# A change to a kernel

A Trainium2 kernel in raw Bass. Each change is traced through the code before it is run; then its result is given, and at the end why.

## The inputs

From the reference program:

~~~python
kernel_name = 'mk_xattn_ffn_d1_seqx_r4_10a197'
~~~

The reference program's inputs, by name, type and shape:

~~~text
x: float32 [16, 112, 256]
ctx_1024: float32 [16, 375, 256]
L0_xattn_w_sim: float32 [768]
L0_xattn_b_sim: float32 [1]
L0_xattn_W_qv: float32 [1024, 256]
L0_xattn_b_qv: float32 [256]
L0_ffn_ln1_w: float32 [4, 256]
L0_ffn_ln2_w: float32 [4, 256]
L0_ffn_wq: float32 [4, 256, 1024]
L0_ffn_wk: float32 [4, 256, 256]
L0_ffn_wv: float32 [4, 256, 256]
L0_ffn_wo: float32 [4, 1024, 256]
L0_ffn_wr: float32 [4, 256, 8]
L0_ffn_wg: float32 [4, 8, 256, 512]
L0_ffn_wu: float32 [4, 8, 256, 512]
L0_ffn_wd: float32 [4, 8, 512, 256]
~~~

## The kernel

This version passes the check below. Parts that the changes do not touch are left out, as marked.

~~~python
from contextlib import ExitStack
import concourse.bass as bass
from concourse import mybir
ALU = mybir.AluOpType
ACT = mybir.ActivationFunctionType
AX_X = mybir.AxisListType.X
F32 = mybir.dt.float32
BF16 = mybir.dt.bfloat16
U32 = mybir.dt.uint32
I32 = mybir.dt.int32
B, S, D = 16, 112, 256
CTX = 375
CR = 125
CB = CTX // CR
L, NH, NKV, HD = 4, 16, 4, 64
FF, E, TOPK = 512, 8, 2
KD = D // 128
GB = 4
GN = GB * S
# ... lines 20 to 22 left out
LEAD = 5
LOADS = 5
SLOT = 128
DECS = 5
PARTS = ((0, 9), (9, 16))
PN = max(z - a for a, z in PARTS)
WHOLE = -(-(PARTS[0][1] * S * TOPK - E * (SLOT - 1)) // SLOT)
NT = B * S * TOPK // SLOT + E - 1
TILES = ((NT + 1) // 2, NT // 2)
FIRST = PARTS[0][1] * S * TOPK // SLOT + E
NK = NT - E
MA = PARTS[0][1] * S // SLOT
MB = ((B - PARTS[0][1]) * S + SLOT - 1) // SLOT
HROWS = NT * SLOT
# ... lines 37 to 80 left out
class Steps:
    def __init__(self, engine, sem, base):
        self.engine, self.sem, self.base, self.n = engine, sem, base, 0
    def __call__(self, instruction):
        self.n += 1
        instruction.then_inc(self.sem, 1)
        self.engine.wait_ge(self.sem, self.base + self.n)
def xattn_ffn(nc, x, ctx_1024, w_sim, b_sim, W_qv, b_qv, ln1_w, ln2_w, wq, wk, wv, wo, wr, wg, wu, wd, const, out):
    with ExitStack() as stack:
        def sb(name, shape, dt=F32):
            return stack.enter_context(nc.sbuf_tensor(name, shape, dt))
        def sem(name):
            return stack.enter_context(nc.semaphore(name))
        sorted_x = nc.dram_tensor("sorted_x", [HROWS, DX], F32, kind="Internal").ap()
        sorted_y = nc.dram_tensor("sorted_y", [HROWS, D], F32, kind="Internal").ap()
        res_d = nc.dram_tensor("res_d", [S, B, D], F32, kind="Internal").ap()
        arena = sb("arena", [128, 3 * E * KD * FF])
        wg_s = arena[:, 0:8192]
        wu_s = arena[:, 8192:16384]
        wd_s = arena[:, 16384:24576]
        at = [0]
        def part(width, p=128):
            at[0] += width
            assert at[0] <= 24576
            return arena[0:p, at[0] - width:at[0]]
        dec = [part(CB * D, CR).rearrange("p (c d) -> p c d", c=CB) for _ in range(DECS)]
# ... lines 107 to 113 left out
        attnT = part(CB * S, CR).rearrange("p (c i) -> p c i", c=CB)
# ... lines 115 to 130 left out
        y_in = sb("y_in", [S, 2, TOPK, D])
        xnT = sb("xnT", [128, 2, KD, TN])
        QKW = 12 * TN
        qk = sb("qk", [128, 2 * QKW])
        q_flat = [qk[:, c * QKW:c * QKW + 8 * TN] for c in range(2)]
        qT = [q.rearrange("p (n t) -> p n t", n=8) for q in q_flat]
        k_flat = [qk[:, c * QKW + 8 * TN:(c + 1) * QKW] for c in range(2)]
        keys = [k.rearrange("p (j x t) -> p j x t", j=2, x=2) for k in k_flat]
        raw = qk[:, 0:KD * (NH + NKV) * HD].rearrange("p (k n) -> p k n", k=KD)
        xe = [sb(f"xe{u}", [128, DX])[:, :] for u in range(2)]
        res_l = qk[0:S, 0:B * D].rearrange("p (b d) -> p b d", b=B)
        v_s = sb("v_s", [S, GB, NKV * HD])
        parena = sb("parena", [128, NH * S])
# ... lines 144 to 149 stand in the diff
        hidT = tarena[:, 512:1024].rearrange("p (c t) -> p c t", c=4)
        ye = [tarena[:, 1024 + 256 * u:1280 + 256 * u] for u in range(2)]
        oT = sb("oT", [128, 2, GN])
        rope = [sb(f"rope{i}", [128, GN]) for i in range(2)]
        xn1 = sb("xn1", [S, 2, D])
        x2T = sb("x2T", [128, KD, S])
        cst = sb("cst", [128, C_END])
        ident = cst[:, C_ID:C_ID + 128]
        ident_b = sb("ident_b", [S, S], BF16)
        causal_b = sb("causal_b", [S, S], BF16)
        low_b = sb("low_b", [S, S], BF16)
        ones_b = sb("ones_b", [S, S], BF16)
        ln1T = sb("ln1T", [128, L + 1, KD])
        ln2T = sb("ln2T", [128, L, KD])
        wr_s = sb("wr_s", [128, L, KD, E])
# ... lines 165 to 170 left out
        route = sb("route", [S, (4 * PN * TOPK + 1) * E + PN * TOPK])
# ... lines 172 to 174 left out
        hot_all, jump_all, mask_all = (route_part(PN * TOPK * E) for _ in range(3))
        rank_all = route_part((PN * TOPK + 1) * E)
        idxf_all = route_part(PN * TOPK)
        oh_b = [sb(f"oh_b{h}", [S, (z - a) * TOPK + 2, E], BF16) for h, (a, z) in enumerate(PARTS)]
# ... lines 179 to 182 left out
        posf = sb("posf", [S, PN * TOPK])
        posn = sb("posn", [S, PN * TOPK], U32)
        pos = sb("pos", [S, B, TOPK], U32)
        pos_x = sb("pos_x", [S, B, TOPK], U32)
        wts = sb("wts", [S, B, TOPK])
# ... lines 188 to 197 left out
        g_tmp = sb("g_tmp", [S, GB + PN])
        ms1, r1 = sb("ms1", [S, GB]), sb("r1", [S, GB])
        ms2, r2 = sb("ms2", [S, B]), sb("r2", [S, PN])
        xsq = sb("xsq", [S, 2, D], BF16)
        mix_b = sb("mix", [S, D])[:, :]
        ps = stack.enter_context(nc.psum_tensor("ps", [128, 8, 512], F32))
        ld_const, ld_const2, ld_xw, ld_ln = sem("ld_const"), sem("ld_const2"), sem("ld_xw"), sem("ld_ln")
        ld_dec = [sem(f"ld_dec{i}") for i in range(DECS)]
        ld_x = [sem(f"ld_x{i}") for i in range(4)]
        ld_wq = sem("ld_wq")
        ld_wo, ld_wv, ld_mw, ld_raw, aw_ready = (sem(n) for n in ("ld_wo", "ld_wv", "ld_mw", "ld_raw", "aw_ready"))
        ld_xe = [sem(f"ld_xe{i}") for i in range(2)]
# ... lines 210 to 215 stand in the diff
        sim_done, max_ready, exp_done, rec_ready, attn_ready, aT_done, aT_ready, hq_done, hq_ready = (sem(n) for n in (
            "sim_done", "max_ready", "exp_done", "rec_ready", "attn_ready", "aT_done", "aT_ready", "hq_done", "hq_ready"))
        bt_top, bt_exp, bt_row, bt_col, hc_ready, wm_ready = (sem(n) for n in (
            "bt_top", "bt_exp", "bt_row", "bt_col", "hc_ready", "wm_ready"))
        eh_ready, xb_ready, p_done, r_ready, x_ready = (sem(n) for n in ("eh_ready", "xb_ready", "p_done", "r_ready", "x_ready"))
        p_v, p_qk, p_sc, p_pt, p_ot, p_wo, p_t2, p_lg, p_t1, p_rt = (sem(n) for n in (
            "p_v", "p_qk", "p_sc", "p_pt", "p_ot", "p_wo", "p_t2", "p_lg", "p_t1", "p_rt"))
        a_key, a_v, a_exp, a_pt, a_ot, a_sq1, a_xn1, a_t1, a_sq2, a_t2, a_rt = (sem(n) for n in (
            "a_key", "a_v", "a_exp", "a_pt", "a_ot", "a_sq1", "a_xn1", "a_t1", "a_sq2", "a_t2", "a_rt"))
        d_rope, d_max, d_norm, d_wo, d_lg, d_x, d_yr, d_oh, d_rt, d_pos, d_te, d_out, d_gate = (sem(n) for n in (
            "d_rope", "d_max", "d_norm", "d_wo", "d_lg", "d_x", "d_yr", "d_oh", "d_rt", "d_pos", "d_te", "d_out", "d_gate"))
        m_tx, m_g, m_u, m_th, m_dn, moe_done = (sem(n) for n in ("m_tx", "m_g", "m_u", "m_th", "m_dn", "moe_done"))
        m_xT, m_tanh, m_hT = (sem(n) for n in ("m_xT", "m_tanh", "m_hT"))
        m_r, m_h, m_y = (sem(n) for n in ("m_r", "m_h", "m_y"))
        dv, dm, dx, passed = sem("dv"), sem("dm"), sem("dx"), sem("passed")
        g_eps, g_r1, g_r2, g_rope = (sem(n) for n in ("g_eps", "g_r1", "g_r2", "g_rope"))
        var_ready, factors_ready = ([sem(f"{n}{i}") for i in ("e", "o")] for n in ("var", "factors"))
        ZP = 112
        zero = tarena[0:ZP, 0:5 * DX].rearrange("p (r d) -> p r d", r=5)
        rows = ZP * 5
        ZERO_STORES = HROWS // rows
        assert HROWS % rows == 0
        block = stack.enter_context(nc.Block())
        def bc(ap, axis, shape):
            return ap.unsqueeze(axis).to_broadcast(shape)
# ... lines 241 to 243 left out
            return 2 * p if b else 2 - 2 * p
        def heads(b, p):
            n = score_bank(b, p)
            return ps[0:S, n:n + 2, 0:GN].rearrange("q n (h k) -> q n h k", k=S)
        @block.sync
        def _(sp):
            sp.dma_start(cst[:, 0:C_HEAD], const[:, 0:C_HEAD]).then_inc(ld_const, 16)
            def load_x(n):
                b0, b1 = X_PIECES[n]
                sp.dma_start(x_sb[:, b0:b1, 0:D], x[b0:b1].rearrange("b s d -> s b d")).then_inc(ld_x[n], 16)
            def load_dec(b):
                if b >= DECS:
# ... lines 256 to 267 stand in the diff
            sp.dma_start(bqv, b_qv.rearrange("(a d) -> a d", a=1).to_broadcast([S, D])).then_inc(ld_wq, 16)
            sp.dma_start(wqv, W_qv.rearrange("(f p k) n -> p f k n", f=4, k=KD)).then_inc(ld_wq, 16)
            load_dec(4)
            load_x(3)
            sp.dma_start(cst[:, C_HEAD:C_END], const[:, C_HEAD:C_END]).then_inc(ld_const2, 16)
            sp.dma_start(ln1T[:, 0:L, :], ln1_w.rearrange("l (p k) -> p l k", k=KD)).then_inc(ld_ln, 16)
            sp.dma_start(ln1T[:, L, :], ln1_w[0].rearrange("(p k) -> p k", k=KD)).then_inc(ld_ln, 16)
            sp.dma_start(ln2T[:, :, :], ln2_w.rearrange("l (p k) -> p l k", k=KD)).then_inc(ld_ln, 16)
            sp.dma_start(wr_s[:, :, :, :], wr.rearrange("l (p k) e -> p l k e", k=KD)).then_inc(ld_ln, 16)
            def layer_of(a, l):
                return a[l] if isinstance(l, int) else a[bass.ds(l, 1)].rearrange("a r c -> (a r) c")
            def raw_weights(l):
# ... lines 280 to 287 left out
            def expert_weights(l):
                for e in range(E):
                    sp.wait_ge(p_wo, l * B + e + 1)
                    for w, s, k in ((wg, wg_s, KD), (wu, wu_s, KD), (wd, wd_s, 4)):
                        src = w[l] if isinstance(l, int) else w[bass.ds(l, 1)].rearrange("a e r c -> (a e) r c")
# ... lines 293 to 295 left out
            load_dec(5)
            load_dec(6)
            raw_weights(0)
            load_dec(7)
            load_dec(8)
            value_weights(0)
            for piece in range(4):
                load_dec(9 + piece)
                out_weights(0, piece)
            for b in range(13, B):
                load_dec(b)
            sp.wait_ge(st_zero, ZERO_STORES * 16)
            for u in range(2):
                sp.dma_start(sorted_y[u:u + 1, :], zero[u:u + 1, 0, 0:D]).then_inc(st_ye[u], 16)
# ... lines 310 to 312 left out
            def layer_io(l, last):
                sp.wait_ge(st_res, 16)
                sp.wait_ge(moe_done, l + 1)
                expert_weights(l)
                if not last:
                    sp.wait_ge(p_sc, l * 32 + 4 * (NP - 2) + 4)
                    raw_weights(l + 1)
                def load_tile(T, u, peeled=False):
                    if not peeled:
                        sp.wait_ge(m_r, l * NT + T - 1)
                        alone(sp)
                    sp.dma_start(xe[u], sorted_x[bass.ds((NT - 1) * SLOT - T * SLOT, SLOT), :]).then_inc(ld_xe[u], 16)
                def store_tile(T, u):
# ... lines 326 to 333 stand in the diff
                        sp.wait_ge(p_wo, (l + 1) * B)
                    if last:
                        gs = slice(GB * piece, GB * piece + GB)
                        sp.dma_start(res_l[:, gs, :], res_d[:, gs, :]).then_inc(ld_res, 16)
                    else:
                        out_weights(l + 1, piece)
                sp.wait_ge(scattered[0], (l + 1) * 16 * PARTS[0][1] * TOPK)
                load_tile(0, 0, True)
                load_tile(1, 1, True)
                if not last:
                    sp.wait_ge(p_v, l * NP + NP)
                    value_weights(l + 1)
# ... lines 346 to 351 left out
                            store_tile(i * 2 + u - 1, 1 - u)
                pair(0, first=True, pieces=True)
                pair(1, pieces=True)
                for i in range(2, WHOLE // 2 - 1):
                    pair(i)
                sp.wait_ge(scattered[1], (l + 1) * 16 * (B - PARTS[0][1]) * TOPK)
                alone(sp)
                with sp.Fori(WHOLE // 2 - 1, NT // 2 - 1) as i:
                    pair(i)
                load_tile(NT - 1, 0)
                for T in range(NT - 4, NT):
                    store_tile(T, T % 2)
# ... lines 364 to 374 stand in the diff
            pool.memset(pos[:, :, :], 0).then_inc(z_ready, 1)
            for h in range(2):
                pool.memset(oh_b[h][:, :, :], 0.0).then_inc(z_ready, 1)
            pool.memset(wts[:, :, :], 0.0).then_inc(z_ready, 1)
            pool.memset(x_sb[:, :, D:DX], 0.0).then_inc(z_ready, 1)
            pool.wait_ge(z_ready, 6)
            ZERO_FROM = B - ZERO_STORES
            assert ZERO_FROM >= 0
            eps = Steps(pool, g_eps, 0)
            def norm_factors(out, var, at=0):
                width = var.shape[-1]
# ... lines 386 to 388 left out
            def row_factors(b, out):
                pool.wait_ge(var_ready[out], b + 1)
                eps(norm_factors(rstd[out][:, b:b + 1], moments[out][:, b, 1:2], GB))
                pool.tensor_scalar(shift[out][:, b:b + 1], moments[out][:, b, 0:1], rstd[out][:, b:b + 1], -1.0,
                                   ALU.mult, ALU.mult).then_inc(factors_ready[out], 1)
            def product(b):
# ... lines 395 to 397 left out
                pool.tensor_tensor(ehT[:, b % 4, :, :], encT[:, b % 8, :, :], hqT[:, b % 4, :, :], ALU.mult).then_inc(eh_ready, 1)
# ... lines 399 to 415 left out
            def gather(l, b):
# ... lines 417 to 419 left out
                for k in range(TOPK):
                    pool.indirect_dma_start(
                        out=y_in[:, b % 2, k, :], out_offset=None,
                        in_=sorted_y[0:2, :] if l == 0 else sorted_y[0:FIRST * SLOT, :] if b < PARTS[0][1] else sorted_y,
                        in_offset=bass.IndirectOffsetOnAxis(ap=pos[:, b, k:k + 1], axis=0)).then_inc(gathered[b % 2], 16)
# ... lines 425 to 428 left out
            def out_factors(l, h):
                a, z = PARTS[h]
                pool.wait_ge(a_sq2, l * B + z)
                norm_factors(r2[:, 0:z - a], ms2[:, a:z], GB).then_inc(g_r2, 1)
# ... lines 433 to 436 left out
            def stored(l, tiles):
                for u in range(2):
                    pool.wait_ge(st_ye[u], (l - 1) * 16 * TILES[u] + (tiles + 1 - u) // 2 * 16 + 16)
            SOONER = (3, 7)
            def attention(l):
                for b in range(B):
# ... lines 443 to 445 left out
                    if b + LEAD + 1 < B:
                        if b + LEAD + 1 == PARTS[0][1]:
                            stored(l, NT)
                        gather(l, b + LEAD + 1)
# ... lines 450 to 456 left out
                    if b == PARTS[0][1]:
                        out_factors(l, 0)
            def scatter(h, b):
                for k in range(TOPK):
                    pool.indirect_dma_start(
                        out=sorted_x if h == 0 else sorted_x[0:HROWS - WHOLE * SLOT, :],
                        out_offset=bass.IndirectOffsetOnAxis(ap=pos_x[:, b, k:k + 1], axis=0),
                        in_=x_sb[:, b, :], in_offset=None).then_inc(scattered[h], 16)
# ... lines 465 to 470 left out
            def move_rows(l):
                scatter_first(l, SOONER[1], PARTS[0][1])
# ... lines 473 to 475 left out
                for b in range(*PARTS[1]):
                    scatter(1, b)
            def ahead(l):
                stored(l, FIRST)
# ... lines 480 to 488 left out
            for i in range(-4, B + 4):
# ... lines 490 to 505 left out
                if ZERO_FROM <= i < B:
                    n = i - ZERO_FROM
                    pool.dma_start(sorted_x[rows * n:rows * n + rows, :].rearrange("(r p) d -> p r d", p=ZP), zero).then_inc(st_zero, 16)
                if i == HEAD_STEP - 4:
                    arrange_weights(1)
            for u in range(2):
                pool.wait_ge(st_ye[u], 16)
            gather(0, 5)
            for l in range(L - 1):
                attention(l)
                move_rows(l)
                arrange_weights(l + 2)
                ahead(l + 1)
# ... lines 519 to 528 stand in the diff
            def turn(b):
                pe.wait_ge(ld_dec[b % DECS], (b // DECS + 1) * 16)
                for k in range(KD):
                    for c in range(CB):
                        last = pe.transpose(ps[:, k, c * CR:c * CR + CR],
                                            dec[b % DECS][:, c, :].rearrange("p (m k) -> p k m", k=KD)[:, k], ident[0:CR, 0:CR])
                    last.then_inc(xT_done, 1)
                pe.wait_ge(enc_ready, b + 1)
                for k in range(KD):
                    last = pe.transpose(ps[:, 2, k * S:k * S + S],
                                        enc[:, b, :].rearrange("p (m k) -> p k m", k=KD)[:, k], ident[0:S, 0:S])
                last.then_inc(xT_done, 1)
            def similar(b):
                pe.wait_ge(decT_ready, 2 * b + 2)
                pe.wait_ge(e3_ready, b + 1)
                for k in range(KD):
                    last = pe.matmul(ps[0:S, 3, 0:CTX], e3T[:, k, :], decT[:, k, :], start=(k == 0), stop=(k == KD - 1))
                last.then_inc(sim_done, 1)
            def batt_rows(m):
                pe.wait_ge(max_ready, 4 * m + 4)
                return pe.transpose(ps[0:2, 4, BT_ROW:BT_ROW + S], simmax[:, 2 * m:2 * m + 2], ident[0:S, 0:S])
            def batt_columns(m):
                pe.wait_ge(bt_row, m + 1)
                if m:
                    pe.wait_ge(hc_ready, m)
                return pe.transpose(ps[0:S, 4, BT_COL:BT_COL + 2], batt_row, ident[0:2, 0:2])
            def contexts(m):
                pe.wait_ge(bt_col, m + 1)
                for j in range(2):
                    for k in range(KD):
# ... lines 559 to 562 left out
            def turn_attn(b):
                pe.wait_ge(attn_ready, b + 1)
                for c in range(CB):
                    last = pe.transpose(ps[0:CR, 4, c * S:c * S + S], attn[b % 2][:, c * CR:c * CR + CR], ident[0:S, 0:S])
                last.then_inc(aT_done, 1)
            def attend(b):
# ... lines 569 to 571 left out
                for k in range(KD):
                    for c in range(CB):
                        last = pe.matmul(ps[:, 5, k * S:k * S + S],
                                         dec[b % DECS][:, c, :].rearrange("p (m k) -> p k m", k=KD)[:, k],
# ... lines 576 to 625 left out
            def layer(l, last_layer):
# ... lines 627 to 665 left out
                def count_rows(h, bank):
                    pe.wait_ge(d_oh, l * 2 + h + 1)
                    N = (PARTS[h][1] - PARTS[h][0]) * TOPK
# ... lines 669 to 675 left out
                wr_l = wr_s[:, bass.ds(l, 1), :, :].rearrange("p a k e -> p (a k) e")
# ... lines 677 to 684 left out
                def up(T, u, e, w, bank, done):
                    for k in range(KD):
                        last = pe.matmul(ps[:, bank, :], xeT[u][:, k, :], w[:, bass.ds(e * 1024 + k * 512, 512)],
# ... lines 688 to 697 left out
                def down(T, u, e):
# ... lines 699 to 701 left out
                    for c in range(4):
                        last = pe.matmul(ps[:, 6, u * D:u * D + D], hidT[:, c, :], wd_s[:, bass.ds(e * 1024 + c * D, D)],
                                         start=(c == 0), stop=(c == 3))
                    last.then_inc(m_dn, 1)
                def expert_of(T):
                    return pe.value_load(tile_e[0:1, bass.ds(T, 1)], min_val=0, max_val=E - 1)
# ... lines 708 to 832 left out
                with pe.Fori(WHOLE // 2, AHEAD // 2) as i:
                    pair(i)
                for T in range(AHEAD, NT):
                    tile(T, T % 2, (T + 1) // 2 + 1, early=not last_layer, end=(T == NT - 1))
                if not last_layer:
                    scores(l + 1, 0, 0)
                turn_hidden(NT - 1, 0)
                if not last_layer:
                    scores(l + 1, 0, 1)
                down(NT - 1, 0, expert_of(NT - 1))
            for i in range(-2, B):
                if i + 1 >= 0 and i + 1 < B:
# ... lines 845 to 852 stand in the diff
                            contexts(i // 2 - 1)
                        batt_rows(i // 2)
# ... lines 855 to 860 stand in the diff
                    for k in range(KD):
                        norm_turn(0, 0, k, 7, k * TN)
                if i == HEAD_STEP:
                    pe.wait_ge(aw_ready, 1)
                    pe.wait_ge(a_t1, 2)
                if i >= HEAD_STEP:
                    if i > HEAD_STEP:
                        pe.wait_ge(d_rope, i - HEAD_STEP)
                    heads_of(0, 0, i - HEAD_STEP, 7)
                if i >= 0:
                    attend(i)
            contexts(NP - 1).then_inc(aT_done, 1)
# ... lines 873 to 886 left out
            for l in range(L):
                layer(l, l == L - 1)
        @block.scalar
        def _(act):
# ... lines 891 to 904 left out
            def normalise(b, out):
                act.wait_ge(factors_ready[out], b + 1)
                src, dst, done = (res[:, b, :], x_sb[:, b, 0:D], x_ready) if out else (x_sb[:, b, 0:D], enc[:, b, :], enc_ready)
                act.activation(dst, src, ACT.Identity, bias=shift[out][:, b:b + 1], scale=rstd[out][:, b:b + 1]).then_inc(done, 1)
            def exponents_x(b):
                act.wait_ge(max_ready, 2 * b + 1)
                act.activation(attn[b % 2][:, 0:CTX], ps[0:S, 3, 0:CTX], ACT.Exp, bias=row_neg[:, b:b + 1],
                               accum_out=row_sum[:, b:b + 1]).then_inc(exp_done, 1)
            def copy_turned(b):
                for k in range(KD):
                    act.wait_ge(xT_done, 3 * b + k + 1)
                    act.activation(decT[:, k, :], ps[:, k, 0:CTX], ACT.Copy).then_inc(decT_ready, 1)
                act.wait_ge(xT_done, 3 * b + 3)
                act.activation(encT[:, b % 8, :, :], ps[:, 2, 0:KD * S].rearrange("p (k i) -> p k i", k=KD),
                               ACT.Copy).then_inc(encT_ready, 1)
            def scale_attn(b):
                act.wait_ge(rec_ready, b + 1)
                act.activation(attn[b % 2][:, 0:CTX], attn[b % 2][:, 0:CTX], ACT.Copy, scale=row_rec[:, b:b + 1]).then_inc(attn_ready, 1)
            def copy_attn(b):
                act.wait_ge(aT_done, b + 1)
                act.activation(attnT, ps[0:CR, 4, 0:CB * S].rearrange("p (c i) -> p c i", c=CB), ACT.Copy).then_inc(aT_ready, 1)
# ... lines 926 to 944 left out
            def copy_in(l, g, k, bank, at, turned=2):
# ... lines 946 to 948 left out
                scale = ln1T[:, l, k:k + 1] if isinstance(l, int) else ln1T[:, bass.ds(l, 1), k]
# ... lines 950 to 967 left out
            def layer(l, last_layer):
# ... lines 969 to 980 left out
                def copy_out(b):
                    act.wait_ge(p_t2, l * B + b + 1)
                    alone(act)
                    for k in range(KD):
                        last = act.activation(x2T[:, k, :], ps[:, 7, k * S:k * S + S], ACT.Copy,
                                              scale=ln2T[:, bass.ds(l, 1), k])
                    last.then_inc(a_t2, 1)
                def gate_exponents(h):
                    act.wait_ge(d_gate, l * 2 + h + 1)
                    n = PARTS[h][1] - PARTS[h][0]
                    act.activation(gate[:, 1, 0:n], gate[:, 0, 0:n], ACT.Exp).then_inc(a_rt, 1)
                def copy_tile(T, u, bank=5):
                    act.wait_ge(m_tx, l * NT + T + 1)
                    alone(act)
                    for k in range(KD):
                        last = act.activation(xeT[u][:, k, :], ps[:, bank, k * SLOT:k * SLOT + SLOT], ACT.Copy,
                                              scale=ln2T[:, bass.ds(l, 1), k])
# ... lines 998 to 1009 left out
                def iteration(b):
# ... lines 1011 to 1017 left out
                    if b + LEAD - 1 < B:
                        square_in(l, b + LEAD - 1)
# ... lines 1020 to 1086 left out
                copy_outputs(B - 1, 1)
                copy_hidden(0)
                tile(1, 1, first=True)
                tile(2, 0)
                tile(3, 1)
                gate_exponents(1)
                with act.Fori(2, AHEAD // 2) as i:
                    tile(i * 2, 0)
                    tile(i * 2 + 1, 1)
                for T in range(AHEAD, NT):
                    tile(T, T % 2, ahead=not last_layer, end=(T == NT - 1))
                copy_hidden(NT - 1)
# ... lines 1099 to 1104 stand in the diff
                if i >= 1 and i % 2:
# ... lines 1106 to 1125 stand in the diff
                    square_in(0, 0, True)
                    square_in(0, 1, True)
                if i == HEAD_STEP - 2:
                    norm_in(0, 0)
                if i == HEAD_STEP - 1:
                    act.wait_ge(ld_ln, 64)
                    for k in range(KD):
                        copy_in(0, 0, k, 7, k * TN)
                if i == HEAD_STEP + 1:
                    spread_keys(0, 0)
                    square_in(0, 2, True)
                    square_in(0, 3, True)
# ... lines 1138 to 1140 left out
            normalise(B - 4, 1)
# ... lines 1142 to 1145 left out
            normalise(B - 3, 1)
            exponents(0, 0, 0)
            normalise(B - 2, 1)
            exponents(0, 0, 1)
            normalise(B - 1, 1)
            for l in range(L):
                layer(l, l == L - 1)
        @block.vector
        def _(dve):
# ... lines 1155 to 1162 left out
            def row_stats(b):
                for n, (b0, b1) in enumerate(X_PIECES):
                    if b == b0:
                        dve.wait_ge(ld_x[n], 16)
                spread_of(x_sb[:, b, 0:D], b, 0)
            def row_max(b):
                dve.wait_ge(sim_done, b + 1)
                step(dve.tensor_reduce(row_top[:, b:b + 1], ps[0:S, 3, 0:CTX], AX_X, ALU.max))
                dve.tensor_scalar(row_neg[:, b:b + 1], row_top[:, b:b + 1], -1.0, None, ALU.mult).then_inc(max_ready, 1)
                dve.scalar_tensor_tensor(out=simmax[:, b:b + 1], in0=row_top[:, b:b + 1], scalar=bsim[:, :],
                                         in1=simrow[:, b:b + 1], op0=ALU.add, op1=ALU.add).then_inc(max_ready, 1)
            def scale_batt(m):
                dve.wait_ge(bt_exp, m + 1)
                step(dve.reciprocal(batt_rec[:, m:m + 1], batt_sum[:, m:m + 1]))
                dve.tensor_scalar(batt_row, batt_row, batt_rec[:, m:m + 1], None, ALU.mult).then_inc(bt_row, 1)
            def mix_weights(b):
# ... lines 1179 to 1184 left out
                for k in range(KD):
                    last = dve.scalar_tensor_tensor(out=wmix[:, b % 2, k, :], in0=wqv[:, 6 + k, :], scalar=hcT[:, b, k:k + 1],
                                                    in1=wqv[:, k, :], op0=ALU.mult, op1=ALU.add)
                last.then_inc(wm_ready, 1)
            def reciprocals(b):
                dve.wait_ge(exp_done, b + 1)
                dve.reciprocal(row_rec[:, b:b + 1], row_sum[:, b:b + 1]).then_inc(rec_ready, 1)
            def row_weights(b):
                if b == 0:
                    dve.wait_ge(ld_xw, 16 * 3)
                dve.wait_ge(enc_ready, b + 1)
                step(dve.scalar_tensor_tensor(out=scratch, in0=enc[:, b, :], scalar=1.0, in1=w1row, op0=ALU.mult, op1=ALU.mult,
                                              accum_out=simrow[:, b:b + 1]))
            def weigh_rows(b):
                dve.wait_ge(encT_ready, b + 1)
                for k in range(KD):
                    last = dve.tensor_scalar(e3T[:, k, :], encT[:, b % 8, k, :], wsT[:, 2, k:k + 1],
                                             wsT[:, 1, k:k + 1], ALU.mult, ALU.add)
                last.then_inc(e3_ready, 1)
            def batt_max(m):
                dve.wait_ge(aT_ready, 2 * m + 1)
                if m:
                    dve.wait_ge(hc_ready, m)
                step(dve.tensor_reduce(batt_top[:, m:m + 1], ps[0:2, 4, BT_ROW:BT_ROW + S], AX_X, ALU.max))
                dve.tensor_scalar(batt_neg[:, m:m + 1], batt_top[:, m:m + 1], -1.0, None, ALU.mult).then_inc(bt_top, 1)
            def add_rows(b):
                dve.wait_ge(p_done, b + 1)
                dve.wait_ge(xb_ready, b + 1)
                dve.tensor_tensor(res[:, b, :], ps[0:S, 6, 0:D], res[:, b, :], ALU.add).then_inc(r_ready, 1)
# ... lines 1214 to 1222 stand in the diff
                step(dve.tensor_tensor(x_sb[:, b, 0:D], x_sb[:, b, 0:D], mix_b, ALU.add))
            def rows_in(step, l, b):
                combine(step, l, b)
                dve.tensor_scalar(x_sb[:, b, 0:D], x_sb[:, b, 0:D], CLIP, -CLIP, ALU.min, ALU.max).then_inc(d_x, 1)
            def rotate(step, l, g, m, bank, between=None):
                dve.wait_ge(p_qk, l * 40 + g * LOADS + m + 1)
                out_c = k_flat[g % 2][:, 0:GN] if m == 0 else q_flat[g % 2][:, (m - 1) * GN:m * GN]
                src = ps[:, bank, 0:GN].rearrange("p (b t) -> p b t", b=GB)
                s = rope[m % 2][:, :].rearrange("p (b t) -> p b t", b=GB)
                dve.tensor_tensor(out_c.rearrange("p (b t) -> p b t", b=GB), src,
                                  bc(cst[:, C_COS:C_COS + S], 1, [128, GB, S]), ALU.mult)
                if m == 0 and not (isinstance(l, int) and l == 0 and g == 0):
# ... lines 1235 to 1239 left out
                for a, z in ((0, 64), (64, 0)):
                    ins = dve.tensor_tensor(s[a:a + 64], src[z:z + 64],
                                            bc(cst[a:a + 64, C_SIN:C_SIN + S], 1, [64, GB, S]), ALU.mult)
                if m == 0:
                    if between and g > 1:
                        ins.then_inc(step.sem, 1)
                        step.n += 1
                        between(2 * g - 3)
                        dve.wait_ge(step.sem, step.base + step.n)
                    else:
                        step(ins)
                    ins = dve.tensor_tensor(rope[0][:, :], out_c, rope[0][:, :], ALU.add)
                ins.then_inc(d_rope, 1)
            def maxima(step, l, b, p):
                dve.wait_ge(p_sc, l * 32 + 2 * b + p + 1)
                hs = slice(8 * p, 8 * p + 8)
                step(dve.tensor_reduce(rmax[:, hs].rearrange("p (n h) -> p n h", n=2), heads(b, p), AX_X, ALU.max))
                dve.tensor_scalar(nmax[:, b % 2, hs], rmax[:, hs], -SCALE, None, ALU.mult).then_inc(d_max, 1)
            def layer(l, last_layer):
                step = Steps(dve, dv, DVE_LEAD + l * DVE_LAYER)
                def scale_probs(b, p):
                    dve.wait_ge(a_exp, l * 32 + 2 * b + p + 1)
                    hs = slice(8 * p, 8 * p + 8)
                    step(dve.reciprocal(rrec[:, hs], rsum[:, b % 2, hs]))
                    dve.tensor_tensor(prob[:, hs, :], prob[:, hs, :], bc(rrec[:, hs], 2, [S, 8, S]),
                                      ALU.mult).then_inc(d_norm, 1)
# ... lines 1266 to 1278 left out
                def choose(h):
                    b0, b1 = PARTS[h]
                    n, N, hs = b1 - b0, (b1 - b0) * TOPK, slice(b0, b1)
                    hot = hot_all[:, 0:N * E].rearrange("p (a e) -> p a e", e=E)
                    idxf = idxf_all[:, 0:N]
                    step(dve.tensor_copy(idxf.rearrange("p (b k) -> p b k", k=TOPK), idx[:, hs, 0:TOPK]))
# ... lines 1285 to 1287 left out
                def factors(h):
                    b0, b1 = PARTS[h]
                    n, hs = b1 - b0, slice(b0, b1)
# ... lines 1291 to 1293 left out
                    step(dve.tensor_scalar(x_sb[:, hs, D + 1], r2[:, 0:n], 0.5, None, ALU.mult))
                    step(dve.tensor_tensor(x_sb[:, hs, D + 2], r2[:, 0:n], x_sb[:, hs, D + 1], ALU.mult))
                    dve.tensor_tensor(gate[:, 0, 0:n], gate[:, 0, 0:n], r2[:, 0:n], ALU.mult).then_inc(d_gate, 1)
                def running(out, values):
                    step(dve.tensor_tensor(tri[:, :, :], bc(values, 1, [S, E, E]),
                                           cst[0:S, C_TRI:C_END].rearrange("p (a e) -> p a e", e=E), ALU.mult))
# ... lines 1300 to 1302 left out
                def copy_ranks(h, bank):
                    N = (PARTS[h][1] - PARTS[h][0]) * TOPK
# ... lines 1305 to 1307 left out
                def tiles_of_first():
                    N = PARTS[0][1] * TOPK
# ... lines 1310 to 1312 left out
                def starts_of_first():
                    N = PARTS[0][1] * TOPK
# ... lines 1315 to 1321 left out
                    step(dve.tensor_scalar(whole[:, :], whole[:, :], float(SLOT), None, ALU.mult))
                    step(dve.tensor_tensor(over[:, :], total, whole[:, :], ALU.subtract))
                    step(dve.scalar_tensor_tensor(out=first[:, :], in0=ends[:, 0, :], scalar=float(SLOT), in1=whole[:, :],
                                                  op0=ALU.mult, op1=ALU.subtract))
                    step(dve.tensor_tensor(jump[:, :], cst[0:S, C_G:C_G + E], whole[:, :], ALU.subtract))
                    step(dve.tensor_tensor(jump[:, :], jump[:, :], first[:, :], ALU.subtract))
                def place_first(part):
                    N = PARTS[0][1] * TOPK
# ... lines 1330 to 1339 left out
                    step(dve.tensor_scalar(far, rank, float(WHOLE * SLOT), float(E * SLOT), ALU.is_ge, ALU.mult))
                    step(dve.tensor_tensor(far, far, spread(jump[:, :], N), ALU.subtract))
                    step(dve.tensor_tensor(far, far, mask, ALU.mult))
                def tiles_of_second():
                    N = (PARTS[1][1] - PARTS[1][0]) * TOPK
# ... lines 1345 to 1352 left out
                    step(dve.scalar_tensor_tensor(out=jump[:, :], in0=jump[:, :], scalar=float(SLOT), in1=cst[0:S, C_G:C_G + E],
                                                  op0=ALU.mult, op1=ALU.subtract))
                    step(dve.tensor_scalar(jump[:, :], jump[:, :], float((E - 1) * SLOT), None, ALU.add))
                def place_second():
                    N = (PARTS[1][1] - PARTS[1][0]) * TOPK
# ... lines 1358 to 1360 left out
                    step(dve.tensor_tensor(far, far, spread(jump[:, :], N), ALU.mult))
# ... lines 1362 to 1364 left out
                def experts_of_later():
# ... lines 1366 to 1369 left out
                    step(dve.tensor_scalar(tew[:, :], tes[:, :], float(E), float(E), ALU.is_ge, ALU.mult))
                    step(dve.tensor_tensor(tes[:, :], tes[:, :], tew[:, :], ALU.subtract))
                    dve.tensor_scalar(tile_e[:, WHOLE + E:NT], tes[:, :], float(E - 1), None, ALU.min).then_inc(d_te, 1)
                def places(h, rank):
                    b0, b1 = PARTS[h]
                    N = (b1 - b0) * TOPK
                    hot = hot_all[:, 0:N * E].rearrange("p (a e) -> p a e", e=E)
                    y, x = (t[:, b0:b1, :].rearrange("p b k -> p (b k)") for t in (pos, pos_x))
                    step(dve.tensor_tensor(rank, rank, hot, ALU.mult))
# ... lines 1379 to 1381 left out
                    step(dve.tensor_scalar(posn[:, 0:N], posn[:, 0:N], 2.0, float((NT - 1) * SLOT), ALU.mult, ALU.add))
                    dve.tensor_tensor(x, posn[:, 0:N], y, ALU.subtract).then_inc(d_pos, 1)
                def gates(h):
                    b0, b1 = PARTS[h]
                    n, hs = b1 - b0, slice(b0, b1)
                    dve.wait_ge(a_rt, l * 2 + h + 1)
                    step(dve.tensor_scalar(gate[:, 0, 0:n], gate[:, 1, 0:n], 1.0, None, ALU.add))
                    step(dve.reciprocal(wts[:, hs, 0], gate[:, 0, 0:n]))
                    step(dve.tensor_tensor(wts[:, hs, 1], wts[:, hs, 0], gate[:, 1, 0:n], ALU.mult))
                for b in range(B):
# ... lines 1392 to 1425 left out
                    if b + LEAD < B:
                        rows_in(step, l, b + LEAD)
# ... lines 1428 to 1437 left out
                def hidden(T, u):
                    inner = Steps(dve, dm, l * NT + T)
                    dve.wait_ge(m_tanh, l * NT + T + 1)
                    inner(dve.scalar_tensor_tensor(out=th, in0=th, scalar=1.0, in1=ps[:, 2 * u, :], op0=ALU.add, op1=ALU.mult))
                    dve.wait_ge(m_u, l * NT + T + 1)
                    dve.scalar_tensor_tensor(out=hid[u], in0=th, scalar=er[:, u, 1:2], in1=ps[:, 2 * u + 1, :],
                                             op0=ALU.mult, op1=ALU.mult).then_inc(m_h, 1)
# ... lines 1445 to 1448 left out
                def finish(b):
                    combine(step, L, b)
                    step(dve.tensor_scalar(x_sb[:, b, 0:D], x_sb[:, b, 0:D], CLIP, -CLIP, ALU.min, ALU.max))
                    if b % GB == 0:
                        dve.wait_ge(ld_res, 16 * (b // GB + 1))
                    dve.tensor_tensor(x_sb[:, b, 0:D], x_sb[:, b, 0:D], res_l[:, b, :], ALU.add).then_inc(d_out, 1)
                def early(T):
# ... lines 1456 to 1458 left out
                    if at < LEAD:
# ... lines 1460 to 1501 left out
                copy_result(NT - 1, 0, NT // 2 + 1)
                if last_layer:
                    for b in range(NT - 2 - AHEAD, B):
                        finish(b)
                else:
                    dve.wait_ge(m_y, (l + 1) * NT)
                    dve.sem_inc(moe_done, 1)
                    assert step.n == DVE_LAYER, step.n
            def startup():
                dve.wait_ge(ld_const2, 16)
                dve.wait_ge(z_ready, 6)
# ... lines 1513 to 1531 stand in the diff
                    add_rows(i - 3)
                if i == HEAD_STEP - 1:
                    startup()
                if i >= HEAD_STEP:
                    rotate(turns, 0, 0, i - HEAD_STEP, 7)
            mix_weights(B - 3)
            dve.wait_ge(x_ready, LEAD)
            dve.sem_inc(d_x, LEAD)
            dve.sem_inc(d_yr, LEAD)
            add_rows(B - 3)
            mix_weights(B - 2)
            maxima(turns, 0, 0, 0)
            mix_weights(B - 1)
            add_rows(B - 2)
            maxima(turns, 0, 0, 1)
            add_rows(B - 1)
            dve.sem_inc(moe_done, 1)
            assert turns.n == DVE_LEAD
# ... lines 1550 to 1557 stand in the diff
assert AHEAD > FIRST and AHEAD % 2 == 0
_INS = ["x", "ctx_1024", "L0_xattn_w_sim", "L0_xattn_b_sim", "L0_xattn_W_qv", "L0_xattn_b_qv", "L0_ffn_ln1_w",
        "L0_ffn_ln2_w", "L0_ffn_wq", "L0_ffn_wk", "L0_ffn_wv", "L0_ffn_wo", "L0_ffn_wr", "L0_ffn_wg", "L0_ffn_wu",
        "L0_ffn_wd"]
def kernel(**inputs):
    import numpy as _np
    import concourse.bacc as _bacc
    from concourse import mybir as _mybir
    from concourse.bass_utils import run_bass_kernel_spmd as _run
    nc = _bacc.Bacc("TRN2", target_bir_lowering=False, num_devices=1)
    arrays, args = {}, []
    given = {name: _np.ascontiguousarray(inputs[name]) for name in _INS}
# ... lines 1570 to 1577 left out
~~~

## The check

Each version is built for the chip and then run in the instruction-level simulator with its race detector on. The run must end, and the outputs must be finite and agree with the reference within bounds. A version can fail by a data race, a semaphore race, a deadlock, NaN or inf, wrong values, a read of memory that it has not written, or a refusal by the build. The simulator fills memory that was never written with NaN and refuses most reads of bytes that still belong to an earlier tile.

## Change 1, to the kernel above

~~~diff
--- before.py
+++ after.py
@@ -144,6 +144,7 @@
         prob = parena[0:S, :].rearrange("q (n k) -> q n k", n=NH)
         tarena = sb("tarena", [128, NKV * GN])
         probT = tarena[0:S, :].rearrange("k (n t) -> k n t", n=NKV)
+        y_late = [arena[0:S, i * TOPK * D:(i + 1) * TOPK * D].rearrange("p (k d) -> p k d", k=TOPK) for i in range(B - PARTS[0][1])]
         xeT = [sb(f"xeT{u}", [128, KD, SLOT]) for u in range(2)]
         th = parena[:, 1024:1536]
         hid = [parena[:, 512:1024], tarena[:, 0:512]]
@@ -210,6 +211,7 @@
         st_ye = [sem(f"st_ye{i}") for i in range(2)]
         st_res, st_zero, st_out, ld_res = sem("st_res"), sem("st_zero"), sem("st_out"), sem("ld_res")
         gathered = [sem(f"gathered{i}") for i in range(2)]
+        late = [sem(f"late{b}") for b in range(PARTS[0][1], B)]
         scattered = [sem(f"scattered{i}") for i in range(2)]
         c_bf, z_ready = sem("c_bf"), sem("z_ready")
         enc_ready, xT_done, decT_ready, encT_ready, e3_ready = (sem(n) for n in ("enc_ready", "xT_done", "decT_ready", "encT_ready", "e3_ready"))
@@ -256,12 +258,11 @@
                     sp.wait_ge(hq_done, b - DECS + 1)
                 sp.dma_start(dec[b % DECS], ctx_1024[b].rearrange("(c p) d -> p c d", p=CR)).then_inc(ld_dec[b % DECS], 16)
             load_x(0)
-            load_dec(0)
             sp.dma_start(wsT[:, :, :], w_sim.rearrange("(g p k) -> p g k", g=3, k=KD)).then_inc(ld_xw, 16)
             sp.dma_start(w1row, w_sim[0:D].rearrange("(a d) -> a d", a=1).to_broadcast([S, D])).then_inc(ld_xw, 16)
             sp.dma_start(bsim[:, :], b_sim.rearrange("(a d) -> a d", a=1).to_broadcast([S, 1])).then_inc(ld_xw, 16)
+            load_x(1)
             load_dec(1)
-            load_x(1)
             load_dec(2)
             load_x(2)
             load_dec(3)
@@ -326,8 +327,8 @@
                     sp.wait_ge(m_y, l * NT + T + 1)
                     sp.dma_start(sorted_y[bass.ds(T * SLOT, SLOT), :], ye[u]).then_inc(st_ye[u], 16)
                 def store_rows(g):
-                    sp.wait_ge(d_out, GB * g + GB)
-                    gs = slice(GB * g, GB * g + GB)
+                    gs = slice(*OUT_PIECES[g])
+                    sp.wait_ge(d_out, gs.stop)
                     sp.dma_start(out[gs].rearrange("b s d -> s b d"), x_sb[:, gs, 0:D]).then_inc(st_out, 16)
                 def between(piece):
                     if piece == 0:
@@ -364,11 +365,11 @@
                     if last and T == NT - 3:
                         store_rows(0)
                 if last:
-                    for g in range(1, B // GB):
+                    for g in range(1, len(OUT_PIECES)):
                         store_rows(g)
             for l in range(L):
                 layer_io(l, l == L - 1)
-            sp.wait_ge(st_out, 16 * (B // GB))
+            sp.wait_ge(st_out, 16 * len(OUT_PIECES))
         @block.gpsimd
         def _(pool):
             pool.memset(tarena[:, :], 0.0).then_inc(z_ready, 1)
@@ -519,10 +520,15 @@
             attention(L - 1)
             move_rows(L - 1)
             stored(L, FIRST)
-            for b in range(B):
-                if b == PARTS[0][1]:
-                    stored(L, NT)
+            for b in range(PARTS[0][1]):
                 gather(L, b)
+            stored(L, NT)
+            for b in range(PARTS[0][1], B):
+                i = b - PARTS[0][1]
+                for k in range(TOPK):
+                    pool.indirect_dma_start(
+                        out=y_late[i][:, k, :], out_offset=None, in_=sorted_y,
+                        in_offset=bass.IndirectOffsetOnAxis(ap=pos[:, b, k:k + 1], axis=0)).then_inc(late[i], 16)
         @block.tensor
         def _(pe):
             pe.wait_ge(ld_const, 16)
@@ -845,8 +851,6 @@
                     similar(i + 1)
                 if i >= 3:
                     project(i - 3, 0)
-                if i + 2 < B:
-                    turn(i + 2)
                 if i >= 0:
                     if i % 2 == 0:
                         if i:
@@ -855,6 +859,8 @@
                     else:
                         batt_columns(i // 2)
                     turn_attn(i)
+                if i + 2 < B:
+                    turn(i + 2)
                 if i >= 3:
                     project(i - 3, 1)
                 if i == HEAD_STEP - 1:
@@ -1099,6 +1105,7 @@
                 if not last_layer:
                     exponents(l + 1, 0, 0)
                     exponents(l + 1, 0, 1)
+            act.dma_start(dec[0], ctx_1024[0].rearrange("(c p) d -> p c d", p=CR)).then_inc(ld_dec[0], 16)
             for i in range(-4, B):
                 if i >= 1:
                     copy_hq(i - 1)
@@ -1106,20 +1113,22 @@
                     batt_exponents(i // 2)
                 if 0 <= i + 3 < B:
                     normalise(i + 3, 0)
-                if 0 <= i + 1 < B:
+                if 3 <= i < B - 1:
                     exponents_x(i + 1)
-                if i >= 4:
-                    normalise(i - 4, 1)
-                if 0 <= i + 2 < B:
-                    copy_turned(i + 2)
-                if 0 <= i + 1 < B:
-                    scale_attn(i + 1)
                 if i >= 0:
                     copy_attn(i)
                     if i % 2:
                         copy_batt(i // 2)
                     elif i:
                         copy_contexts(i // 2 - 1)
+                if 0 <= i + 2 < B:
+                    copy_turned(i + 2)
+                if -1 <= i < 3:
+                    exponents_x(i + 1)
+                if 0 <= i + 1 < B:
+                    scale_attn(i + 1)
+                if i >= 4:
+                    normalise(i - 4, 1)
                 if i == 4:
                     make_bf16()
                 if i == HEAD_STEP - 3:
@@ -1214,9 +1223,14 @@
                 dve.wait_ge(r_ready, b + 1)
                 spread_of(res[:, b, :], b, 1)
             def combine(step, l, b):
-                dve.wait_ge(gathered[b % 2], l * (16 * TOPK * B // 2) + (b // 2 + 1) * 16 * TOPK - 16 * TOPK * ((LEAD + 1 - b % 2) // 2))
-                step(dve.tensor_scalar(mix_b, y_in[:, b % 2, 0, :], wts[:, b, 0:1], None, ALU.mult))
-                ins = dve.scalar_tensor_tensor(out=mix_b, in0=y_in[:, b % 2, 1, :], scalar=wts[:, b, 1:2], in1=mix_b,
+                rows = [y_in[:, b % 2, k, :] for k in range(TOPK)]
+                if l == L and b >= PARTS[0][1]:
+                    dve.wait_ge(late[b - PARTS[0][1]], 16 * TOPK)
+                    rows = [y_late[b - PARTS[0][1]][:, k, :] for k in range(TOPK)]
+                else:
+                    dve.wait_ge(gathered[b % 2], l * (16 * TOPK * B // 2) + (b // 2 + 1) * 16 * TOPK - 16 * TOPK * ((LEAD + 1 - b % 2) // 2))
+                step(dve.tensor_scalar(mix_b, rows[0], wts[:, b, 0:1], None, ALU.mult))
+                ins = dve.scalar_tensor_tensor(out=mix_b, in0=rows[1], scalar=wts[:, b, 1:2], in1=mix_b,
                                                op0=ALU.mult, op1=ALU.add)
                 ins.then_inc(d_yr, 1)
                 dve.wait_ge(d_yr, l * B + b + 1)
@@ -1513,19 +1527,26 @@
                 dve.tensor_copy(tile_e[:, WHOLE:WHOLE + E], cst[0:1, C_E:C_E + E])
             turns = Steps(dve, dv, 0)
             for i in range(-4, B):
+                if i >= 1 and i % 2:
+                    scale_batt(i // 2)
                 if 0 <= i + 1 < B:
                     row_max(i + 1)
-                if i >= 1 and i % 2:
-                    scale_batt(i // 2)
                 if i >= 3:
                     mix_weights(i - 3)
-                if 0 <= i + 1 < B:
+                if 3 <= i < B - 1:
                     reciprocals(i + 1)
-                if i + 4 < B:
+                    if i + 4 < B:
+                        row_stats(i + 4)
+                if 0 <= i + 2 < B:
+                    if i >= 3:
+                        row_weights(i + 2)
+                    weigh_rows(i + 2)
+                    if i < 3:
+                        row_weights(i + 2)
+                if i < 3:
+                    if i >= -1:
+                        reciprocals(i + 1)
                     row_stats(i + 4)
-                if 0 <= i + 2 < B:
-                    row_weights(i + 2)
-                    weigh_rows(i + 2)
                 if i >= 0 and i % 2 == 0:
                     batt_max(i // 2)
                 if i >= 3:
@@ -1550,8 +1571,9 @@
             for l in range(L):
                 layer(l, l == L - 1)
 RANKS = 256
+OUT_PIECES = ((0, 4), (4, 8), (8, 12), (12, 14), (14, 15), (15, 16))
 BT_ROW, BT_COL, BT_HC = 3 * S, 4 * S, 4 * S + 2
-X_PIECES = ((0, 2), (2, 4), (4, 8), (8, B))
+X_PIECES = ((0, 1), (1, 4), (4, 8), (8, B))
 HEAD_STEP = B - LOADS
 RANK_STEP = PARTS[0][1] + 1
 AHEAD = NT - 9
~~~

### Trace

1. Hunks, in order.
 - `y_late`: seven views of `arena[0:S, ...]`, 512 columns each, columns 0 to 3584.
 - `late`: seven new semaphores.
 - SP: `load_dec(0)` removed, `load_x(1)` moved before `load_dec(1)`.
 - `store_rows`: pieces come from `OUT_PIECES`, and the final `st_out` count follows.
 - Pool: the last gathers for b = 9..15 go into `y_late` and increment `late`.
 - PE: `turn(i + 2)` moves behind `turn_attn(i)`.
 - ACT: issues the load of `dec[0]`. In its loop, `exponents_x` moves behind `copy_turned` for i < 3, and other calls move.
 - DVE `combine`: row source chosen by b.
 - DVE loop: `scale_batt` first, `weigh_rows` before `row_weights` for i < 3, `reciprocals` later for i < 3.
 - `OUT_PIECES` added, `X_PIECES` recut.

2. `y_late` overlaps `wg_s` (columns 0 to 8192), experts 0 to 3. Is the last layer still reading those weights? Pool runs `stored(L, NT)` first, which waits for `st_ye[u]` to reach 3·16·TILES[u] + TILES[u]·16 + 16, meaning every store of the last layer plus the initial one. Each store waits for `m_y`, which follows the tile's down product, and the Trainium skill's TensorE page states that matmuls complete in program order. The weight reads are over. No later expert load follows the last layer, so the reuse closes.

3. Readers of `late`: `combine(step, L, b)` with b ≥ 9 waits for `late[b - 9]` ≥ 32, and two gathers of 16 make 32. `finish(b)` runs from NT - 2 - AHEAD = 7 to 15 at the end, so both branches are used: b = 7, 8 read `y_in`, and 9..15 read `y_late`. The gathers read `pos` for the second part. `scatter` of those rows precedes them on Pool, and `d_pos` is incremented by the instruction that reads `y`; the exact wait is in left-out lines. Operands are fp32 SBUF at partition 0, which is legal for VectorE.

4. `OUT_PIECES`: stops are 4, 8, 12, 14, 15, 16, and `d_out` counts one per finished b. Six stores add 96, and the last wait asks for 16·6 = 96. The names are module globals defined before the kernel is called. This agrees.

5. `X_PIECES` starts are 0, 1, 4, 8. `row_stats` waits for `ld_x[n]` at b equal to each start, so rows 0, 1, 4 and 8 each have a wait. No printed reader is left ahead of its piece.

6. `dec[0]` by ACT: `turn(0)` waits for `ld_dec[0]` ≥ 16. The second increment belongs to `load_dec(5)` on SP, which first waits for `hq_done` ≥ 1, which is downstream of `turn(0)`. The two DMAs on that semaphore are therefore not in flight together.

7. PE order now: `similar(i+1)`, `project`, batt work, `turn_attn(i)`, `turn(i+2)`, `project`, `attend(i)`. Can the loops lock?
 - At i = 0, `turn_attn(0)` needs `attn_ready` ≥ 1 from `scale_attn(0)` in ACT's i = -1, which needs `reciprocals(0)` in DVE's i = -1.
 - That DVE trip first runs `weigh_rows(1)`, needing `copy_turned(1)`, which needs `turn(1)` in PE's i = -1, where no `turn_attn` runs.
 - At i = 2, `copy_attn(2)` precedes `copy_turned(4)` on ACT as `turn_attn(2)` precedes `turn(4)` on PE.
 - At i = 3, `exponents_x(4)` comes before `copy_attn(3)` and `copy_turned(5)` and needs `row_max(4)`, hence `similar(4)`, the first PE call of that trip, whose inputs come from the i = 2 trips.
 
 No cycle appears in the printed lines.

8. Banks 0 to 2: `turn(i+2)` overwrites what `copy_turned(i+1)` reads. `similar(i+1)`, earlier on PE, waits for `decT_ready` ≥ 2(i+1)+2, and for `e3_ready`, which follows `encT_ready`. Those banks are ordered.

9. Bank 3: `similar(b)` writes `ps[0:S, 3, 0:CTX]`, and `row_max(b)` and `exponents_x(b)` read it. What keeps `similar(b+1)` from overwriting it under `exponents_x(b)`? `similar` has just two waits: `pe.wait_ge(decT_ready, 2 * b + 2)` and `pe.wait_ge(e3_ready, b + 1)`. Before the change, ACT at i = -1 ran `exponents_x(0)` and then `copy_turned(1)`, so `decT_ready` ≥ 4 implied that `exponents_x(0)` was behind it. Now `if -1 <= i < 3: exponents_x(i + 1)` stands after `copy_turned(i + 2)`, so `decT_ready` reaches 4 before `exponents_x(0)` starts.

10. Does `e3_ready` restore it? Its second increment is `weigh_rows(1)` in DVE's i = -1. Formerly `reciprocals(0)`, with `dve.wait_ge(exp_done, b + 1)`, stood before it. Now `weigh_rows(1)` comes first and `reciprocals(0)` after, so `e3_ready` = 2 does not imply `exp_done` = 1. `row_max(0)` precedes it and orders only DVE's own read.

11. PE between `similar(0)` and `similar(1)`: the i = -1 trip holds `turn(1)`, with waits on `ld_dec[1]` and `enc_ready` ≥ 2; i ≥ 0 work is absent. At i = 0 `similar(1)` is the first call. Nothing waits for `exp_done`, `rec_ready` or `attn_ready` ≥ 1. So ACT's read of bank 3 for b = 0 and PE's write for b = 1 are unordered. After `copy_turned(1)`, ACT begins a 375-column exponent while DVE runs two 112-column operations before PE may start. By the printed shapes an overlap is likely as well as possible. The same holds for b = 1 to 3 unless a left-out wait in `attend` covers it. From i = 3 on, `exponents_x` again precedes `copy_turned`. The PSUM page of the Trainium skill says a TensorE write against a ScalarE read in one bank and quadrant is a collision error.

12. `weigh_rows(0)` reads `wsT`. The visible wait, `dve.wait_ge(ld_xw, 16 * 3)`, sits in `row_weights(0)`, which for i = -2 now runs after it. Its own wait, `encT_ready`, is not a wait on that DMA's semaphore. DVE's lines before the loop are left out, so a wait there is not ruled out. On the printed lines no wait on `ld_xw` precedes this DVE read of what the DMA writes.

13. Weighing: the `y_late` reuse, counts and loop order hold. The order around bank 3 is lost on every schedule for b = 0, with all deciding lines printed. The `wsT` read, met slightly earlier, is of the same kind if nothing else orders it. The forecast is that the race detector reports a data race in the startup loop.

Verdict before the run: it fails with a data race (chance of passing: 5 in 100).

### Result

The version failed with a data race.

~~~text
PsumBankConflict: PSUM bank conflict (core 0): PE WRITE(ps) and the earlier Activation READ(ps) both use PSUM bank 3, partitions 0-31, and nothing orders them: the earlier instruction is Activation instruction #11 and engine PE is only synchronized with Activation instructions through #10.
Prior Instruction I-15594 : ACT Activation wait:S[max_ready]>=1 out=[dt.float32@arena_set+12494:[[24576, 112], [1, 375]], dt.float32@arena_set+21582:[[24576, 112], [1, 1]]] in=[dt.float32@ps_set+1536:[[4096, 112], [1, 375]], dt.float32@arena_set+21566:[[24576, 112], [1, 1]], 1, 0] func=ActivationFunctionType.Exp  update:S[exp_done]++1
Current Instruction I-2556 :  PE Matmult wait:S[e3_ready]>=2 out=[dt.float32@ps_set+1536:[[4096, 112], [1, 375]]] in=[dt.float32@arena_set+3840:[[24576, 128], [1, 375]], dt.float32@arena_set+12270:[[24576, 128], [1, 112]]] start_tensor_calc=True stop_tensor_calc=False tile_size=(128, 128) tile_position=(0, 0) 
~~~

## Trying a fix

Steps 9 to 11 found it: Activation instruction #11 is `exponents_x(0)` (`max_ready` at 1), and the PE write with `e3_ready` at 2 is `similar(1)`, in bank 3. PE lacks a wait for `exp_done`. The `wsT` order of step 12 is mended too.

~~~diff
--- before.py
+++ after.py
@@ -546,4 +546,6 @@
                 last.then_inc(xT_done, 1)
             def similar(b):
+                if b:
+                    pe.wait_ge(exp_done, b)
                 pe.wait_ge(decT_ready, 2 * b + 2)
                 pe.wait_ge(e3_ready, b + 1)
@@ -1206,4 +1208,6 @@
                                               accum_out=simrow[:, b:b + 1]))
             def weigh_rows(b):
+                if b == 0:
+                    dve.wait_ge(ld_xw, 16 * 3)
                 dve.wait_ge(encT_ready, b + 1)
                 for k in range(KD):
~~~

`similar(b)` now follows the exponent of b - 1, which ACT issues in its previous trip from inputs of PE's previous trip, so no cycle arises. The next increment of `exp_done` depends on `similar(b)`, so the count is safe. `ld_xw` gets exactly 48, and its wait now precedes the first `wsT` read. No space is added. The remaining risk is a second fault in the moved calls or the late gathers, where some waits are left out. Chance of passing: 83 in 100.

The patched version passed the check.

The run confirms that the two waits together pass the check; the patched version was not run on a chip. It cures the bank 3 fault by holding `similar(b)` for b = 1 to 4 behind the exponent of b - 1, an overlap in one bank that was never safe. From b = 5 on, `exponents_x(b - 1)` already precedes `copy_turned(b)` on ACT, so the `decT_ready` wait implied that order. "The `wsT` order of step 12 is mended too" treats as a fault what step 12 left open.

## Why change 1 failed

Before the change ACT ran the exponent before `copy_turned(i + 2)`, and DVE ran `reciprocals(i + 1)` before `weigh_rows(i + 2)`, so both waits of `similar` implied that the read was over. For i < 3 the change reverses both orders, so neither wait covers `exponents_x(0)` any longer.

The fault is real on a chip if the two accesses overlap there: the Trainium skill's PSUM page says that a TensorE write against a ScalarE read in one bank and quadrant raises a collision error, and the reader mostly gets wrong data.

The trace in hindsight. Steps 9 to 11 decided it and named the pair that the message reports.

Step 12 left open a wait in left-out DVE lines. Its doubt about `wsT` finds no support in the message: `similar(1)` waits for `e3_ready` ≥ 2, so `weigh_rows(0)` had run by then with no report. Step 3 left the `pos` order to lines not printed; the patched version carries the same gathers and passed. Step 11's hedge about `attend` for b = 1 to 3 stays open, since the message names b = 0 alone and the patch orders every later b. Step 7's finding of no cycle agrees with the pass of the patched version.

To carry over. When calls are reordered on two engines, list which completions each untouched wait on a third engine used to imply, and check for every buffer and PSUM bank that the last read is still ordered before the next write, for example by a wait for the reader's own semaphore or, where the reader is a compute instruction, by a wait for a compute instruction that still follows that read on its engine or behind a wait for it.
